# A change to a kernel

A Trainium2 kernel in raw Bass. Each change is traced through the code before it is run; then its result is given, and at the end why.

## The inputs

From the reference program:

~~~python
kernel_name = 'mk_recurrent_d2_jaxref_r8_e2d2df'
~~~

The reference program's inputs, by name, type and shape:

~~~text
L0_attn_x: float32 [2, 2048, 128]
L0_attn_Wq: float32 [128, 128]
L0_attn_bq: float32 [128]
L0_attn_Wk: float32 [128, 128]
L0_attn_bk: float32 [128]
L0_attn_Wv: float32 [128, 128]
L0_attn_bv: float32 [128]
L0_attn_Wo: float32 [128, 128]
L0_attn_bo: float32 [128]
L0_attn_rw: float32 [16, 8, 64]
L0_ffn_Wg: float32 [128, 8]
L0_ffn_W1: float32 [8, 128, 256]
L0_ffn_b1: float32 [8, 256]
L0_ffn_W2: float32 [8, 256, 128]
L0_ffn_b2: float32 [8, 128]
L1_attn_rope_cos: float32 [508, 4]
L1_attn_rope_sin: float32 [508, 4]
L1_attn_wq: float32 [128, 128]
L1_attn_wk: float32 [128, 128]
L1_attn_wv: float32 [128, 128]
L1_attn_wo: float32 [128, 128]
L1_attn_q_norm_w: float32 [8]
L1_attn_k_norm_w: float32 [8]
L1_ffn_Wg: float32 [128, 8]
L1_ffn_bg: float32 [8]
L1_ffn_W1: float32 [8, 128, 512]
L1_ffn_W2: float32 [8, 512, 128]
~~~

## The kernel

This version passes the check below. Parts that the changes do not touch are left out, as marked.

~~~python
from contextlib import ExitStack
import concourse.bass as bass
from concourse import mybir
F32 = mybir.dt.float32
BF16 = mybir.dt.bfloat16
ALU = mybir.AluOpType
ACT = mybir.ActivationFunctionType
X_AXIS = mybir.AxisListType.X
P = 128
BATCH, SEQ, D = 2, 2048, 128
TOK = BATCH * SEQ
TILES = TOK // P
CHUNK = 512
# ... lines 14 to 92 left out
def normalise(k, tag, Wg, wait_gate, rows=None, load=None, x_dram=None):
    nc = k.nc
    x, xnT, bank = k.x, k.xnT, k.bank
    with ExitStack() as ctx:
# ... lines 97 to 117 left out
        def _(dve):
            def centre(g):
                if x_dram is not None:
                    dve.wait_ge(k.x_in[g], 16)
                nc.vector.tensor_reduce(total[:, tiles(g)], x[:, tiles(g), :], X_AXIS, ALU.add).then_inc(summed, 1)
# ... lines 123 to 127 left out
            def variance(g):
                dve.wait_ge(squared, g + 1)
                nc.vector.tensor_reduce(total[:, tiles(g)], sq[:, tiles(g), :], X_AXIS, ALU.add).then_inc(varred, 1)
                dve.wait_ge(varred, 2 * g + 1)
                nc.vector.tensor_scalar(var[:, tiles(g)], total[:, tiles(g)], 1.0 / D, LN_EPS, ALU.mult, ALU.add).then_inc(varred, 1)
# ... lines 133 to 184 left out
def keys_and_routing(k, w, r0, rows, sorted_dram, qT, num_w, den_w, corrections):
    nc = k.nc
    xnT, bank = k.xnT, k.bank
    with ExitStack() as ctx:
        sem = stage_semaphores(k, ctx, "kr_", again=True)
        sb = lambda name, shape, dt=F32: ctx.enter_context(nc.sbuf_tensor(f"kr_{name}", shape, dt))
# ... lines 191 to 336 left out
        def _(dve):
            tt, ts, red, cp = nc.vector.tensor_tensor, nc.vector.tensor_scalar, nc.vector.tensor_reduce, nc.vector.tensor_copy
            def take_values(n):
# ... lines 340 to 343 left out
                tt(v[:, at:at + TPC, :, 0:2 * DK], bank[:, P_BANK + (3 * n + 2) % 2, :].rearrange("p (t j e) -> p t j e", t=TPC, j=PAIRS),
                   bc(w.bv[:, :].rearrange("p (j e) -> p j e", j=PAIRS).unsqueeze(1), [P, TPC, PAIRS, 2 * DK]),
                   ALU.add).then_inc(v_out, 1)
            def feature(u, r):
# ... lines 348 to 350 left out
                ts(feat[:, u % RING, r, :], bank[:, F_BANK + r, :], 0.0, EPS, ALU.max, ALU.add).then_inc(feat_out, 1)
# ... lines 352 to 380 left out
            step(red(one[:, :], p[:, :, :], X_AXIS, ALU.add))
# ... lines 382 to 388 left out
            for turn in range(2):
# ... lines 390 to 401 left out
                if turn == 0:
                    step(nc.vector.scalar_tensor_tensor(left[:, :, :], hot[0][:, :, :], -2.0, left[:, :, :], ALU.mult, ALU.add))
                    settled()
            tt(mask[:, :, :], hot[0][:, :, :], hot[1][:, :, :], ALU.add).then_inc(hot_ready, 1)
# ... lines 406 to 414 left out
            while d < TILES:
                cp(counts[1 - i][:, 0:d, :], counts[i][:, 0:d, :])
                step(tt(counts[1 - i][:, d:TILES, :], counts[i][:, d:TILES, :], counts[i][:, 0:TILES - d, :], ALU.add))
# ... lines 418 to 425 left out
            step(red(mine, over[:, :, :], X_AXIS, ALU.add))
# ... lines 427 to 429 left out
            step(red(end, upto[:, :, :], X_AXIS, ALU.add))
# ... lines 431 to 435 left out
            step(tt(left[:, :, :], counts[i][:, :, :], bc(start.unsqueeze(1), wide), ALU.add))
# ... lines 437 to 439 left out
            step(tt(left[:, :, :], left[:, :, :], within, ALU.add))
            settled()
            for i in range(2):
                step(tt(mask[:, :, :], left[:, :, :], hot[i][:, :, :], ALU.mult))
                settled()
                step(red(one[:, :], mask[:, :, :], X_AXIS, ALU.add))
# ... lines 446 to 451 left out
            def last_steps():
                step(tt(past[:, :, :], bc(k.number[:, :].unsqueeze(2), [P, SLOT_TILES0, EXPERTS]), bc(end.unsqueeze(1), [P, SLOT_TILES0, EXPERTS]), ALU.is_ge))
                settled()
                step(red(at[:, :], past[:, :, :], X_AXIS, ALU.add))
# ... lines 456 to 459 left out
                for i in range(2):
                    step(tt(mask[:, :, :], p[:, :, :], hot[i][:, :, :], ALU.mult))
                    settled()
                    step(red(r0.gate[i][:, :], mask[:, :, :], X_AXIS, ALU.add))
# ... lines 464 to 474 left out
def sorted_pairs_of_experts(k, WB, r0, sorted_dram, made_dram):
    nc = k.nc
    bank = k.bank
# ... lines 478 to 483 left out
    with ExitStack() as ctx:
        sem = stage_semaphores(k, ctx, "ep_", again=True)
        sb = lambda name, shape, dt=F32: ctx.enter_context(nc.sbuf_tensor(f"ep_{name}", shape, dt))
# ... lines 487 to 545 left out
        def _(dve):
# ... lines 547 to 552 left out
            for j in range(SLOT_TILES0):
# ... lines 554 to 559 left out
                nc.vector.tensor_tensor(slots[:, j, :], bank[:, Y_BANK + j % R, 0:D], wt[:, j % R, B2_AT:B2_AT + D], ALU.add).then_inc(y_out, 1)
# ... lines 561 to 583 left out
def queries_and_gate(k, w, r0, made_dram, qT, num_w, den_w, corrections, y):
    nc = k.nc
    bank = k.bank
    with ExitStack() as ctx:
        sem = stage_semaphores(k, ctx, "qg_", again=True)
        sb = lambda name, shape, dt=F32: ctx.enter_context(nc.sbuf_tensor(f"qg_{name}", shape, dt))
# ... lines 590 to 685 left out
        def _(dve):
            def divide(n):
# ... lines 688 to 694 left out
                nc.vector.scalar_tensor_tensor(outT[:, n % 2, :], bank[:, N_BANK + n % 2, :], corrections[:, 2 * b:2 * b + 1], slot,
                                               ALU.add, ALU.mult).then_inc(out_ready, 1)
            def both_rows(n):
                for t in range(n * TPC, (n + 1) * TPC):
                    dve.wait_ge(scaled, t + 1)
                    nc.vector.scalar_tensor_tensor(y[0][:, t, :], y[1][:, t, :], r0.gate[1][:, t:t + 1], y[0][:, t, :],
                                                   ALU.mult, ALU.add).then_inc(summed, 1)
            def biased(n):
# ... lines 703 to 705 left out
                nc.vector.tensor_tensor(product[:, n % 2, :].rearrange("p (t d) -> p t d", t=TPC), bank[:, S_BANK, :].rearrange("p (t d) -> p t d", t=TPC),
                                        bc(w.bo[:, :].unsqueeze(1), [P, TPC, D]), ALU.add).then_inc(s_out, 1)
            def add(n):
# ... lines 709 to 713 left out
                nc.vector.tensor_tensor(flat(k.x), flat(k.x), product[:, n % 2, :], ALU.add).then_inc(added, 1)
            for n in range(CHUNKS + 2):
# ... lines 716 to 720 left out
                if n >= 2:
                    add(n - 2)
# ... lines 723 to 737 left out
def route_and_operands(k, w, bg, rows, r, sorted_dram, slots_of, U, V):
    nc = k.nc
    bank, xnT = k.bank, k.xnT
# ... lines 741 to 747 left out
    with ExitStack() as ctx:
        sem = stage_semaphores(k, ctx, "ro_")
        sb = lambda name, shape, dt=F32: ctx.enter_context(nc.sbuf_tensor(f"ro_{name}", shape, dt))
# ... lines 751 to 890 left out
        def _(dve):
# ... lines 892 to 905 left out
            tt(p[:, :, :], logits, bc(bg[:, :].unsqueeze(1), wide), ALU.add).then_inc(logits_read, 1)
# ... lines 907 to 916 left out
            step(red(one[:, :], p[:, :, :], X_AXIS, ALU.add))
# ... lines 918 to 927 left out
            while d < TILES:
                cp(counts[1 - i][:, 0:d, :], counts[i][:, 0:d, :])
                step(tt(counts[1 - i][:, d:TILES, :], counts[i][:, d:TILES, :], counts[i][:, 0:TILES - d, :], ALU.add))
# ... lines 931 to 934 left out
            step(red(mine, over[:, :, :], X_AXIS, ALU.add))
            step(tt(upto[:, :, :], upto[:, :, :], bc(mine.unsqueeze(1), [P, EXPERTS, EXPERTS]), ALU.mult))
            step(red(end, upto[:, :, :], X_AXIS, ALU.add))
            step(tt(start, end, mine, ALU.subtract))
            step(ts(start, start, float(P), None, ALU.mult))
            step(tt(left[:, :, :], counts[i][:, :, :], bc(start.unsqueeze(1), wide), ALU.add))
            step(tt(left[:, :, :], left[:, :, :], totals, ALU.subtract))
            step(tt(left[:, :, :], left[:, :, :], within, ALU.add))
            step(tt(left[:, :, :], left[:, :, :], hot[:, :, :], ALU.mult))
            step(red(one[:, :], left[:, :, :], X_AXIS, ALU.add))
            cp(r.slot[:, :], one[:, :]).then_inc(slot_ready, 1)
            step(tt(past[:, :, :], bc(k.number[:, 0:SLOT_TILES].unsqueeze(2), [P, SLOT_TILES, EXPERTS]), bc(end.unsqueeze(1), [P, SLOT_TILES, EXPERTS]), ALU.is_ge))
            step(red(at[:, :], past[:, :, :], X_AXIS, ALU.add))
# ... lines 948 to 950 left out
            red(col[:, :], p[:, :, :].rearrange("p t e -> p e t"), X_AXIS, ALU.add).then_inc(sum_ready, 1)
            dve.wait_ge(sum_done, 1)
            step(ts(col[:, :], bank[:, SUM_BANK, 0:EXPERTS], EPS, None, ALU.add))
# ... lines 954 to 956 left out
            red(r.gate[:, :], p[:, :, :], X_AXIS, ALU.add)
            steps = 0
            def statistics(g):
                dve.wait_ge(squared, g + 1)
                total = st[:, g % R, 0]
                red(total, by_head(rest[:, g % R]), X_AXIS, ALU.add).then_inc(summed, 1)
                dve.wait_ge(summed, g + 1)
                ts(total, total, 1.0 / DK, EPS, ALU.mult, ALU.add).then_inc(stat, 1)
# ... lines 965 to 970 left out
            def rope(g):
# ... lines 972 to 982 left out
                tt(x1, rot[:, 2], rot[:, 3], ALU.add).then_inc(roped, 1)
# ... lines 984 to 1008 left out
    bank = k.bank
# ... lines 1010 to 1013 left out
        sb = lambda name, shape, dt=F32: ctx.enter_context(nc.sbuf_tensor(f"{tag}_{name}", shape, dt))
# ... lines 1015 to 1077 left out
                    hidden(j + 1)
                made(j)
        @block.gpsimd
        def _(pool):
            for par in range(2):
                pool.memset(k.queries[par][:, :], 0.0).then_inc(rows_cleared, 1)
                pool.memset(k.keys[par][:, :], 0.0).then_inc(rows_cleared, 1)
                pool.memset(k.values[par][:, :, :, DK + 1:32], 0.0).then_inc(rows_cleared, 1)
                pool.memset(k.values[par][:, :, :, DK:DK + 1], 1.0).then_inc(rows_cleared, 1)
            pool.wait_ge(rows_cleared, 8)
            for par in range(2):
                pool.memset(k.keys[par][SHIFT:SHIFT + PARTS, :], 1.0).then_inc(rows_ready, 1)
                pool.memset(k.keys[par][HEAD_ROWS + SHIFT:HEAD_ROWS + SHIFT + PARTS, :], 1.0).then_inc(rows_ready, 1)
        @block.vector
        def _(dve):
            dve.wait_ge(k.experts_in, 32)
            for j in range(SLOT_TILES):
                u = j % R
                at = dve.value_load(r.weight_at[0:1, j:j + 1], min_val=0, max_val=(EXPERTS - 1) * r.hidden)
                if j >= R:
                    dve.wait_ge(y_ready, j - R + 1)
                nc.vector.tensor_copy(w1[:, u, :], W1[:, bass.ds(at, r.hidden)]).then_inc(w1_ready, 1)
                nc.vector.tensor_copy(w2[:, u, :], W2[:, bass.ds(at, HB * D)]).then_inc(w2_ready, 1)
        @block.scalar
        def _(act):
            def take(n):
                act.wait_ge(x_turned, n + 1)
                if n >= TR:
                    act.wait_ge(h_ready, (n - TR + 1) * TPC)
                cols = len(in_turn(n)) * P
                at = n % TR * CHUNK
                nc.scalar.activation(slotsT[:, at:at + cols], bank[:, T_BANK + n % T_BANKS, 0:cols], ACT.Copy).then_inc(xT_out, 1)
            def relu(j):
                act.wait_ge(h_ready, j + 1)
                if j >= R:
                    act.wait_ge(y_ready, j - R + 1)
                nc.scalar.activation(hT[:, j % R, :], bank[:, H_BANK + j % R, 0:HB * P], ACT.Relu).then_inc(h_out, 1)
            def keep(j):
                act.wait_ge(y_ready, j + 1)
                act.wait_ge(x_turned, j // TPC + 1)
                nc.scalar.activation(slot(j), bank[:, Y_BANK + j % R, 0:D], ACT.Copy).then_inc(y_out, 1)
            take(0)
            take(1)
            relu(0)
            for j in range(SLOT_TILES):
                if j % TPC == 1 and j // TPC + 2 < NT:
                    take(j // TPC + 2)
                if j + 1 < SLOT_TILES:
                    relu(j + 1)
                keep(j)
def softmax_attention(k, U, V, attn, gather):
    nc = k.nc
    bank = k.bank
    NK = SEQ // P
    QC = SEQ // CHUNK
    NPAIRS = BATCH * PAIRS
    NCHUNKS = NPAIRS * QC
    S = 2 * NK
    WIDE = 1
    PER_TILE = QC // WIDE
    UNITS = 2 * TPC * PER_TILE
    HALF = CHUNK // 2
    R = 3
    MR = 4 // WIDE
    S_BANK, M_BANK, O_BANK = 0, 3, 7
    PR = 16
    G = 4
    AHEAD = 20
    FIRST_SCORES = G
    SUMS_AT, SHIFTS_AT, COPY_AT = 12, 28, 4
    NSUMS = 2 * TPC * (DK + 1)
    GATHERED = TILES // (2 * QC)
    with ExitStack() as ctx:
        sem = stage_semaphores(k, ctx, "at_")
        sb = lambda name, shape, dt=F32: ctx.enter_context(nc.sbuf_tensor(f"at_{name}", shape, dt))
        queries, keys, values = k.queries, k.keys, k.values
        probs = k.shared[:, :].rearrange("p (n t) -> p n t", n=PR)
        tops = sb("tops", [P, 2, 2 * TPC, PER_TILE])
        neg = sb("neg", [P, 2 * TPC])
        left = sb("left", [P, 2, 2 * TPC])
        shift = sb("shift", [P, TPC, P], BF16)
        sumsT = sb("sumsT", [P, 2, HALF])
        inv = sb("inv", [P, 2, 2 * TPC])
        sums_rows = sb("sums_rows", [P, 2, NSUMS])
        (cleared, copy_allowed, v_loaded, m_ready, m_out, neg_ready, shift_step, shift_ready, shiftT_ready, shift_in, s_ready,
         p_ready, p_used, sums_out, turned, sums_read, inv_ready, attn_out) = (
            sem(n) for n in ("cleared", "copy_allowed", "v_loaded", "m_ready", "m_out", "neg_ready", "shift_step", "shift_ready",
                             "shiftT_ready", "shift_in", "s_ready", "p_ready", "p_used", "sums_out", "turned", "sums_read", "inv_ready",
                             "attn_out"))
        q_loaded, k_loaded = k.q_loaded, k.k_loaded
        block = ctx.enter_context(nc.Block())
        head_of = lambda s: s // 2 % 2
        keys_of = lambda s: s // G * 2 + s % 2
        maximum_of = lambda a: (1 - head_of(a), a // (2 * QC), a // G * 2 % QC + a % 2)
        head_rows = lambda h: slice(h * HEAD_ROWS, (h + 1) * HEAD_ROWS)
        unit_bank = lambda u: M_BANK + u % MR * WIDE
        turns = [("shifts", 0, 0)]
        for n in range(NCHUNKS):
            for s in range(S):
                if s == SUMS_AT and n:
                    turns.append(("sums", n - 1, 0))
                if s == SHIFTS_AT and n + 1 < NCHUNKS:
                    turns.append(("shifts", n + 1, 0))
                turns.append(("score", n, s))
        turns.append(("sums", NCHUNKS - 1, 0))
        turn_of = {of: i for i, of in enumerate(turns)}
        bank_of = lambda kind, n, s=0: S_BANK + turn_of[kind, n, s] % R
        @block.sync
        def _(sp):
            for pair in range(2, NPAIRS):
                sp.wait_ge(p_used, (pair - 1) * QC * S // G)
                load_rows(k, sp, U, pair, 0, q_loaded[pair % 2])
                load_rows(k, sp, U, pair, 1, k_loaded[pair % 2])
        @block.gpsimd
        def _(pool):
            pool.memset(shift[:, :, :], 0.0).then_inc(cleared, 1)
            def before_copy():
                pool.sem_inc(copy_allowed, 1)
            def load(pair):
                before_copy()
                for h in range(2):
                    at = pair * 2 * DK + h * DK
                    nc.gpsimd.tensor_copy(values[pair % 2][:, :, h, 0:DK], V[:, :, at:at + DK]).then_inc(v_loaded, 1)
            def parts(m):
                pool.wait_ge(neg_ready, m + 1)
                if m:
                    pool.wait_ge(shiftT_ready, m)
                of = lambda i: shift[:, :, :].rearrange("p t (h r) -> p h t r", h=2)[:, :, :, SHIFT + i]
                src = neg[:, :].rearrange("p (h t) -> p h t", h=2)
                rest = [left[:, i, :].rearrange("p (h t) -> p h t", h=2) for i in range(2)]
                before_copy()
                nc.gpsimd.tensor_copy(of(0), src).then_inc(shift_step, 1)
                pool.wait_ge(shift_step, 4 * m + 1)
                nc.gpsimd.tensor_tensor(rest[0], src, of(0), ALU.subtract).then_inc(shift_step, 1)
                pool.wait_ge(shift_step, 4 * m + 2)
                before_copy()
                nc.gpsimd.tensor_copy(of(1), rest[0]).then_inc(shift_step, 1)
                pool.wait_ge(shift_step, 4 * m + 3)
                nc.gpsimd.tensor_tensor(rest[1], rest[0], of(1), ALU.subtract).then_inc(shift_step, 1)
                pool.wait_ge(shift_step, 4 * m + 4)
                before_copy()
                nc.gpsimd.tensor_copy(of(2), rest[1]).then_inc(shift_ready, 1)
            def normalise_sums(n):
                pair, c = divmod(n, QC)
                pool.wait_ge(sums_read, n + 1)
                pool.wait_ge(inv_ready, n + 1)
                of = sums_rows[:, n % 2, :].rearrange("p (t h e) -> p t h e", h=2, e=DK + 1)
                to = attn[:, c * TPC:(c + 1) * TPC, pair * 2 * DK:(pair + 1) * 2 * DK]
                nc.gpsimd.tensor_tensor(to.rearrange("p t (h e) -> p t h e", h=2), of[:, :, :, 0:DK],
                                        bc(inv[:, n % 2, :].rearrange("p (t h) -> p t h", h=2).unsqueeze(3), [P, TPC, 2, DK]), ALU.mult).then_inc(attn_out, 1)
            pool.wait_ge(cleared, 1)
            load(0)
            parts(0)
            for n in range(NCHUNKS):
                pair, c = divmod(n, QC)
                if n + 1 < NCHUNKS:
                    parts(n + 1)
                if n:
                    normalise_sums(n - 1)
                if c == 0 and pair + 1 < NPAIRS:
                    if pair:
                        pool.wait_ge(p_used, n * S // G)
                    load(pair + 1)
                if pair >= NPAIRS - 2:
                    first = (n - (NPAIRS - 2) * QC) * GATHERED
                    for t in range(first, first + GATHERED):
# ... lines 1244 to 1246 left out
        def _(pe):
# ... lines 1248 to 1289 left out
            def weigh(n, g, half):
# ... lines 1291 to 1298 left out
                for j in range(4):
                    q, h = divmod(j, 2)
                    s = G * g + 2 * h + half
                    mm = nc.tensor.matmul(bank[32 * j:32 * j + 32, O_BANK, 0:HALF], values[pair % 2][:, kt, h, :],
                                          probs[:, s % PR, q * HALF:(q + 1) * HALF], start=(kt == 0), stop=(kt == NK - 1),
# ... lines 1304 to 1306 left out
            def transposed_sums(n):
                pe.wait_ge(sums_out, n + 1)
                free_bank("sums", n)
                out = bank[:, bank_of("sums", n), 0:NSUMS].rearrange("p (q t e) -> p q t e", q=2, t=2)
                for t in range(2):
                    mm = nc.tensor.matmul(out[:, :, t, :], sumsT[:, n % 2, t * P:(t + 1) * P],
                                          k.sum_columns[:, :].rearrange("p (q e) -> p q e", q=2), start=True, stop=True)
                mm.then_inc(turned, 1)
            for a in range(S):
                maximum(0, a)
            for a in range(AHEAD):
                maximum(1, a)
                if a == AHEAD // 2:
                    shifts(0)
                if a >= AHEAD - FIRST_SCORES:
                    score(0, a - (AHEAD - FIRST_SCORES))
            for n in range(NCHUNKS):
                last = n == NCHUNKS - 1
                ahead = (n + 1) * S + AHEAD
                for s in range(FIRST_SCORES, S if last else S + FIRST_SCORES):
                    score(n + s // S, s % S)
                    if ahead < NCHUNKS * S:
                        maximum(*divmod(ahead, S))
                        ahead += 1
                    if s == SHIFTS_AT - 1 and not last:
                        shifts(n + 1)
                    if s == SUMS_AT - 1 and n:
                        transposed_sums(n - 1)
                    g = s // G - 1
                    if s % G == 1 and g:
                        weigh(n, g, 0)
                    if s % G == 3:
                        if g == 0:
                            weigh(n, g, 0)
                        weigh(n, g, 1)
            for half in range(2):
                weigh(n, S // G - 1, half)
            transposed_sums(n)
        @block.scalar
        def _(act):
            def take_shifts(m):
                act.wait_ge(shiftT_ready, m + 1)
                pair, c = divmod(m, QC)
                for h in range(2):
                    rows = slice(h * HEAD_ROWS + SHIFT, h * HEAD_ROWS + SHIFT + PARTS)
                    nc.scalar.activation(queries[pair % 2][rows, c * CHUNK:(c + 1) * CHUNK],
                                         bank[rows, bank_of("shifts", m), 0:HALF].bitcast(BF16), ACT.Copy).then_inc(shift_in, 1)
            def exponential(n, s):
                act.wait_ge(s_ready, n * S + s + 1)
                groups = n * (S // G) + s // G + 1 - PR // G
                if s % G == 0 and groups > 0:
                    act.wait_ge(p_used, groups)
                nc.scalar.activation(probs[:, s % PR, :], bank[:, bank_of("score", n, s), :], ACT.Exp).then_inc(p_ready, 1)
            def take_sums(n):
                act.wait_ge(p_used, (n + 1) * (S // G))
                if n >= 2:
                    act.wait_ge(turned, n - 1)
                nc.scalar.activation(sumsT[:, n % 2, :], bank[:, O_BANK, 0:HALF], ACT.Copy).then_inc(sums_out, 1)
            def read_sums(n):
                act.wait_ge(turned, n + 1)
                if n >= 2:
                    act.wait_ge(attn_out, n - 1)
                nc.scalar.activation(sums_rows[:, n % 2, :], bank[:, bank_of("sums", n), 0:NSUMS], ACT.Copy).then_inc(sums_read, 1)
            take_shifts(0)
            for n in range(NCHUNKS):
                for s in range(S):
                    exponential(n, s)
                    if s == COPY_AT - 1 and n:
                        take_sums(n - 1)
                    if s == SUMS_AT - 1 and n:
                        read_sums(n - 1)
                    if s == SHIFTS_AT - 1 and n + 1 < NCHUNKS:
                        take_shifts(n + 1)
            take_sums(n)
            read_sums(n)
        @block.vector
        def _(dve):
            def invert(n):
                dve.wait_ge(sums_read, n + 1)
                if n >= 2:
# ... lines 1387 to 1392 stand in the diff
                    at = unit_bank(m * UNITS + u)
                    dve.wait_ge(m_ready, m * UNITS + u + 1)
                    nc.vector.tensor_reduce(tops[:, m % 2, h * TPC + qt, kb // WIDE:kb // WIDE + 1],
                                            bank[:, at:at + WIDE, :].rearrange("p b n -> p (b n)"), X_AXIS, ALU.max).then_inc(m_out, 1)
                if m:
                    dve.wait_ge(shift_ready, m)
                dve.wait_ge(m_out, (m + 1) * UNITS)
                nc.vector.tensor_reduce(neg[:, :], tops[:, m % 2], X_AXIS, ALU.max, negate=True).then_inc(neg_ready, 1)
                if m >= 2:
                    invert(m - 2)
            for n in range(NCHUNKS - 2, NCHUNKS):
                invert(n)
def finish(k, w, attn, g_rows, r, out_dram):
    nc = k.nc
    bank = k.bank
    GB = SEQ // CHUNK
    NG = BATCH * GB
    R = 4
    with ExitStack() as ctx:
        sem = stage_semaphores(k, ctx, "fin_")
        sb = lambda name, shape: ctx.enter_context(nc.sbuf_tensor(f"fin_{name}", shape, F32))
        attnT = sb("attnT", [P, R, CHUNK])
        product = sb("product", [P, R, CHUNK])
        g_ready, turned, taken, projected, gated, added = (
            sem(n) for n in ("g_ready", "turned", "taken", "projected", "gated", "added"))
        block = ctx.enter_context(nc.Block())
        out_tiles = out_dram.rearrange("b (t p) d -> p (b t) d", p=P)
        tiles = lambda n: range(n * TPC, (n + 1) * TPC)
        @block.tensor
        def _(pe):
            for n in range(NG + 1):
                if n < NG:
                    if n >= R:
                        pe.wait_ge(taken, n - R + 1)
                    b, c = divmod(n, GB)
                    for t in range(TPC):
                        mm = nc.tensor.transpose(bank[:, n % R, t * P:(t + 1) * P], attn[:, c * TPC + t, b * D:(b + 1) * D], k.ident[:, :])
                    mm.then_inc(turned, 1)
                if n:
                    m = n - 1
                    pe.wait_ge(taken, m + 1)
                    if m >= R:
                        pe.wait_ge(gated, m - R + 1)
                    for t in range(TPC):
                        mm = nc.tensor.matmul(bank[:, R + m % R, t * P:(t + 1) * P], attnT[:, m % R, t * P:(t + 1) * P], w.woT[:, :],
                                              start=True, stop=True)
                    mm.then_inc(projected, 1)
        @block.scalar
        def _(act):
            for n in range(NG):
                if n % 2 == 0:
                    act.wait_ge(r.gathered[n * TPC // GT], 16 * GT)
                for t in tiles(n):
                    ins = nc.scalar.activation(g_rows[:, t, :], g_rows[:, t, :], ACT.Silu, scale=r.gate[:, t:t + 1])
                ins.then_inc(g_ready, 1)
                act.wait_ge(turned, n + 1)
                if n >= R:
                    act.wait_ge(projected, n - R + 1)
                nc.scalar.activation(attnT[:, n % R, :], bank[:, n % R, :], ACT.Copy).then_inc(taken, 1)
        @block.vector
        def _(dve):
            flat = lambda a, n: a[:, n * TPC:(n + 1) * TPC, :].rearrange("p t d -> p (t d)")
            for n in range(NG):
                dve.wait_ge(projected, n + 1)
                dve.wait_ge(g_ready, n + 1)
                if n >= R:
                    dve.wait_ge(added, n - R + 1)
                nc.vector.tensor_tensor(product[:, n % R, :], bank[:, R + n % R, :], flat(g_rows, n), ALU.mult).then_inc(gated, 1)
                dve.wait_ge(gated, n + 1)
                nc.vector.tensor_tensor(flat(k.x, n), flat(k.x, n), product[:, n % R, :], ALU.add).then_inc(added, 1)
        @block.sync
        def _(sp):
            for n in range(NG):
                sp.wait_ge(added, n + 1)
                sp.dma_start(out_tiles[:, n * TPC:(n + 1) * TPC, :], k.x[:, n * TPC:(n + 1) * TPC, :]).then_inc(k.stored, 16)
            sp.wait_ge(k.stored, 16 * NG)
def build(nc, a, out):
    with ExitStack() as whole:
        def sb(ctx, name, shape, dt=F32):
            return ctx.enter_context(nc.sbuf_tensor(name, shape, dt))
# ... lines 1473 to 1475 left out
        k.bank = whole.enter_context(nc.psum_tensor("bank", [P, 8, CHUNK], F32))
# ... lines 1477 to 1494 left out
        k.before = sb(whole, "before", [P, P])
# ... lines 1496 to 1629 left out
~~~

## The check

Each version is built for the chip and then run in the instruction-level simulator with its race detector on. The run must end, and the outputs must be finite and agree with the reference within bounds. A version can fail by a data race, a semaphore race, a deadlock, NaN or inf, wrong values, a read of memory that it has not written, or a refusal by the build. The simulator fills memory that was never written with NaN and refuses most reads of bytes that still belong to an earlier tile.

## Change 1, to the kernel above

~~~diff
--- before.py
+++ after.py
@@ -1387,6 +1387,8 @@
                     dve.wait_ge(attn_out, n - 1)
                 of = sums_rows[:, n % 2, :].rearrange("p (t h e) -> p t h e", h=2, e=DK + 1)
                 nc.vector.reciprocal(inv[:, n % 2, :].rearrange("p (t h) -> p t h", h=2), of[:, :, :, DK]).then_inc(inv_ready, 1)
+                if n == 0:
+                    nc.vector.tensor_tensor_reduce(sumsT[:, 1, :], sumsT[:, 0, :], bank[:, 3, 0:HALF], 1.0, -3e38, ALU.add, ALU.max, neg[:, 0:1])
             for m in range(NCHUNKS):
                 for u in range(UNITS):
                     h, qt, kb = maximum_of(u * WIDE)
~~~

### Trace

1. The diff has one hunk, in `softmax_attention`, vector block, inside `invert(n)`. After `reciprocal(...).then_inc(inv_ready, 1)`, and only for `n == 0`, it adds a `tensor_tensor_reduce`. It writes `sumsT[:, 1, :]` (256 fp32), reads `sumsT[:, 0, :]` and `bank[:, 3, 0:HALF]`, and takes `neg[:, 0:1]` as accumulator output. It increments no semaphore and adds no wait.

2. Operand legality. `sumsT` is `[P, 2, HALF]`, with HALF = 256, F32. `bank` is `[P, 8, CHUNK]` F32, so `bank[:, 3, 0:256]` lies in one bank. `neg` is `[P, 2 * TPC]` F32, so `[:, 0:1]` is a valid `[P, 1]`. One tensor input is in PSUM and one in SBUF, both starting at partition 0. The Trainium skill's PSUM page allows VectorE at most one tensor input from PSUM, which is met. No refusal shows in shapes, dtypes or memories.

3. When does it run? UNITS = 2*4*4 = 32. The vector loop calls `if m >= 2: invert(m - 2)`, so `invert(0)` comes at m = 2, after 96 unit reductions. Directly before it stands `tensor_reduce(neg[:, :], tops[:, m % 2], ...).then_inc(neg_ready, 1)`, which raises `neg_ready` to 3. Then come `wait_ge(sums_read, 1)`, the reciprocal and the new instruction.

4. Are the initial reads written? `sumsT[:, 0, :]` is written by `take_sums(0)`. `invert(0)` waits for `sums_read` 1; `read_sums(0)` waits for `turned` 1, and `transposed_sums(0)` waits for `sums_out` 1. That chain closes the first read. Bank 3 holds maximum results since unit 0, so never-written memory is not met there.

5. Who else uses `neg` at that time? Pool runs `parts(2)` during its n = 1 trip. Its first line, `pool.wait_ge(neg_ready, m + 1)`, passes at 3, before the new instruction. It also waits for `shiftT_ready` 2. Then `tensor_copy(of(0), src)` and `tensor_tensor(rest[0], src, of(0), ALU.subtract)` both read all of `neg`, column 0 included. Does any vector wait hold the new write until these finish? The original protection is `if m: dve.wait_ge(shift_ready, m)` before the next reduction into `neg`. For the reads of `parts(2)` that means `shift_ready` 3, awaited only at m = 3. The new write comes in the m = 2 trip, where only `shift_ready` 2 was awaited, and that covers `parts(1)`.

6. Could `sums_read` supply the missing order by another path? PE begins n = 1 with `ahead` = 2*32+20 = 84 and advances one per s from 4, so unit 95, the last of m = 2, is at s = 15. `transposed_sums(0)` is at s = 11, and `shifts(2)`, which depends on `parts(2)`, at s = 27. Thus `turned` 1 and `sums_read` 1 do not depend on `parts(2)`. The Pool's `normalise_sums(0)` comes after `parts(2)` and is awaited nowhere before `invert(0)`. Vector's write to `neg[:, 0:1]` and the Pool reads remain unordered. This is a data race; both become eligible after the same increment of `neg_ready`.

7. Bank 3: `unit_bank(u) = M_BANK + u % 4`, so unit 96 (m = 3, first unit) goes to bank 3. PE issues `maximum` for it at s = 16 of n = 1. Unit 92 was the previous user, reduced before the neg reduction. The new reader posts no semaphore, so no PE wait can name its completion before unit 96 is written. The body of `maximum` is left out, so its exact wait is unseen. Only vector increments could order it, and the next `m_out` increment after the new instruction belongs to reducing unit 96 itself. A PE write against this vector read is thus a second exposure, and the PSUM page says such overlap in a bank and quadrant raises a collision.

8. `sumsT[:, 1, :]`: `take_sums(1)` comes on ScalarE at n = 2, s = 3, after `p_used` 16. PE by then has gone on to maximum units well past 100, which need reductions issued after the new instruction. This overlap is probably ordered indirectly. `sumsT[:, 1]` is also refilled by `take_sums(1)` before `transposed_sums(1)` reads it, so its junk does not flow on.

9. Value effect: had Pool read after the write, `neg` column 0 would hold a maximum of sums, giving a wrong shift for chunk 2. That depends on timing, whereas the missing order exists on every schedule. The forecast is a reported data race on `neg` or bank 3, ahead of any comparison of outputs.

Verdict before the run: it fails with a data race (chance of passing: 3 in 100).

### Result

The version failed with a data race.

~~~text
PsumBankConflict: PSUM bank conflict (core 0): DVE READ(bank) and the earlier PE WRITE(bank) both use PSUM bank 3, partitions 0-31, and nothing orders them: the earlier instruction is PE instruction #2036 and engine DVE is only synchronized with PE instructions through #2030.
Prior Instruction I-10115 :  PE Matmult wait:S[at_m_out]>=93 out=[dt.float32@bank_set+1536:[[4096, 128], [1, 512]]] in=[dt.bfloat16@keys0_set+131072:[[2048, 64], [1, 512]], dt.bfloat16@queries0_set+132608:[[2048, 64], [1, 128]]] start_tensor_calc=True stop_tensor_calc=True tile_size=(64, 128) tile_position=(64, 0)  update:S[at_m_ready]++1
Current Instruction I-29201 : DVE TENSOR_TENSOR_REDUCE_ADD_MAX out=[dt.float32@at_sumsT_set+256:[[512, 128], [1, 256]], dt.float32@at_neg_set:[[8, 128], [1, 1]]] in=[dt.float32@at_sumsT_set:[[512, 128], [1, 256]], dt.float32@bank_set+1536:[[4096, 128], [1, 256]], -300000000000000000000000000000000000000, 1] isa_opcode=174 verify=True op_name=TENSOR_TENSOR_REDUCE_ADD_MAX rd1_en=True subdim=0 shape=CustomDveShape.TTSS imm2=0.0 row=1 perf_max=0 stateful=False 
~~~

## Trying a fix

Step 7 found it: instruction #2036 is `maximum`'s write to bank 3, released by `at_m_out` 93, whereas DVE knows PE only through #2030. Step 5's `neg` race remains behind it. At `n == NCHUNKS - 1` both users are finished; a counted completion ends the operation.

~~~diff
--- before.py
+++ after.py
@@ -1388,6 +1388,7 @@
                 of = sums_rows[:, n % 2, :].rearrange("p (t h e) -> p t h e", h=2, e=DK + 1)
                 nc.vector.reciprocal(inv[:, n % 2, :].rearrange("p (t h) -> p t h", h=2), of[:, :, :, DK]).then_inc(inv_ready, 1)
-                if n == 0:
-                    nc.vector.tensor_tensor_reduce(sumsT[:, 1, :], sumsT[:, 0, :], bank[:, 3, 0:HALF], 1.0, -3e38, ALU.add, ALU.max, neg[:, 0:1])
+                if n == NCHUNKS - 1:
+                    nc.vector.tensor_tensor_reduce(sumsT[:, 1, :], sumsT[:, 0, :], bank[:, 3, 0:HALF], 1.0, -3e38, ALU.add, ALU.max, neg[:, 0:1]).then_inc(inv_ready, 1)
+                    dve.wait_ge(inv_ready, NCHUNKS + 1)
             for m in range(NCHUNKS):
                 for u in range(UNITS):
~~~

The last `invert` follows every maximum reduction, so bank 3 has no later writer in this stage. Its `sums_read` wait follows the last `turned`, hence both slots of `sumsT` and, likely through the left-out shift code, Pool's reads of `neg`. The extra `inv_ready` increment follows the one Pool counts and raises no earlier wait. The remaining risks are the custom instruction accepting the increment and left-out semaphore bookkeeping between stages; both look small. Chance of passing: 88 in 100.

The patched version passed the check.

The pass shows no order missing for the moved operation. It cures the fault: before the new read the vector engine has waited, through `m_ready`, for bank 3's last writer in the stage. The `neg` order is given by `invert(63)`'s printed wait for `attn_out` 62, which `normalise_sums(61)` raises after `parts(63)`; the left-out shift code that the forecast names is likely another path. It gives up running at chunk 0 and reads later contents. The added increment and wait were not tested alone. Placing the operation after the last `invert` loop would do too. The patched version was not run on a chip.

## Why change 1 failed

The rule, from the message and the Trainium skill's PSUM page, is that two engines on one bank and quadrant must be ordered. In the kernel before the change each unit is read once, after its `m_ready` wait, and its `m_out` increment releases the bank.

A chip can be harmed: by the PSUM page, overlap in one bank and quadrant raises `PSUM_COLLISION` and colliding reads mostly get wrong data (not run).

The trace in hindsight. The bank 3 conflict was reached, but ranked behind `neg`. Step 7 decided it. The body of `maximum` is left out; the message settles that doubt with its wait for 93.

Step 6 errs in "both become eligible after the same increment of `neg_ready`": the vector engine produces that increment and does not await it, the new instruction needs `sums_read` 1, and `parts(2)` also needs `shiftT_ready` 2. The missing order on `neg` stands in the code all the same, though the message does not name it. In the patched version the write to `neg` comes after the last `sums_read` wait, which likely follows Pool's last reads through the left-out shift code. Step 8's "probably" is not tested by the results, since the patched version writes `sumsT[:, 1, :]` only after the last chunk.

To carry over. When an added instruction reads a rotating PSUM bank outside its wait-and-release pair, find which unit next takes that bank and what releases it. If the release was already posted before the new read, and the new read posts none, the next TensorE write is unordered with it, unless another chain of waits orders the two.
